# A change to a kernel

A Trainium2 kernel in raw Bass. Each change is traced through the code before it is run; then its result is given, and at the end why.

## The inputs

From the reference program:

~~~python
kernel_name = 'mk_perceiver_d1_seqx_r8_4dff60'
~~~

The reference program's inputs, by name, type and shape:

~~~text
x: float32 [64, 64, 128]
ctx_1024: float32 [64, 128, 128]
L0_xattn_Wq: float32 [128, 128]
L0_xattn_bq: float32 [128]
L0_xattn_Wk: float32 [128, 128]
L0_xattn_bk: float32 [128]
L0_xattn_Wv: float32 [128, 128]
L0_xattn_bv: float32 [128]
L0_xattn_Wo: float32 [128, 128]
L0_xattn_bo: float32 [128]
L0_xattn_gamma: float32 [128]
L0_xattn_beta: float32 [128]
L0_attn_Wq: float32 [128, 128]
L0_attn_bq: float32 [128]
L0_attn_Wk: float32 [128, 128]
L0_attn_bk: float32 [128]
L0_attn_Wv: float32 [128, 128]
L0_attn_bv: float32 [128]
L0_attn_Wo: float32 [128, 128]
L0_attn_bo: float32 [128]
L0_ffn_shared_w1: float32 [512, 128]
L0_ffn_shared_w2: float32 [128, 512]
L0_ffn_experts_w1: float32 [8, 512, 128]
L0_ffn_experts_w2: float32 [8, 128, 512]
L0_ffn_gate_w: float32 [8, 128]
~~~

## The kernel

This version passes the check below. Parts that the changes do not touch are left out, as marked.

~~~python
import numpy as np
import concourse.bass as bass
from concourse import mybir
from contextlib import ExitStack
F32 = mybir.dt.float32
F16 = mybir.dt.float16
BF16 = mybir.dt.bfloat16
U32 = mybir.dt.uint32
I32 = mybir.dt.int32
ALU = mybir.AluOpType
ACT = mybir.ActivationFunctionType
AX = mybir.AxisListType
B, S, SK, D = 64, 64, 128, 128
HEADS = 16
HD = D // HEADS
P = 128
EPS = 1e-5
E, HID = 8, 512
XSCALE = float(HD) ** -0.5
ASCALE = float(D) ** -0.5
MASKED = -1e30
CONSTS = 57
NT = B * S // P
HALVES = 16
PAIRS = 2
CB = 4
GROUPS = 4
JH = 4
UNITS = PAIRS * GROUPS
VW = 2 * HD + 1
NE = E + 1
CH = HID // P
RING = 4
GT = 4
FG = NT // GT
EARLY = 3
BEFORE = 6
BT = 2
BR = BT * P
U_N = GT * P
BU = CH // 2
T = B * S
REGION = T + BR
ROW = D + 2
BLOCKS = -(-((2 * T + E * (BR - 1)) // BR) // 8) * 8
LB = 8
N0 = BEFORE * CH
N1 = N0 + BLOCKS * BU
NU = N1 + (FG - BEFORE) * CH
NOWHERE = 1 << 20
ROWS = ["xbq", "xbk", "xbv", "xbo", "abq", "abk", "abv", "abo", "gamma", "beta"]
MATS = ["xWq", "xWk", "xWv", "xWo", "aWq", "aWk", "aWv", "aWo"]
MISC = [("xnT", 0, 1, 0), ("lg", 0, 0, 0), ("qk", 0, -2, 1),
        ("v2", 1, -2, 0), ("s", 1, -2, 1),
        ("q", 2, 1, 0), ("oT", 2, -1, 1),
        ("ctxT", 3, 1, 0), ("y", 3, -1, 1),
        ("k", 4, 1, 0), ("rank", 4, 0, 0), ("pT", 4, -2, 1),
        ("v", 5, 1, 1), ("av", 5, -2, 0),
        ("x2T", 6, -3, 1), ("z", 6, -2, 0),
        ("x1T", 7, -1, 1)]
ONCE = ("lg", "rank")
GATE_STEPS = 9
PARTS = ((0, NT - 8), (NT - 8, NT))
PART_STEP = HALVES - 1
SENT = {PART_STEP: (0, 0, 0, 0, 0, 0, 1, 1), PART_STEP + 1: (2, 2, 2, 1, 0, 0, 3, 0), PART_STEP + 2: (0, 0, 4, 4, 4, 3, 0, 0)}
assert PARTS[0][1] <= 2 * (PART_STEP - 3)
WEIGHTS_FROM = HALVES * 8 + 2
LAG = 2
ON_POOL = (1, 4, 6)
WSCALE = 256.0
SLOT_OF = {n: s for n, s, _, _ in MISC}
def valid(h):
    return not isinstance(h, int) or 0 <= h < HALVES
def runs(name, h):
    return valid(h) and (name not in ONCE or isinstance(h, int) and h == PART_STEP)
def need(eng, sem, value):
    if not isinstance(value, int) or value > 0:
        eng.wait_ge(sem, value)
def perceiver(nc, x, ctx, mats, rows, sw1, sw2, ew1, ew2, gate_w, out):
    es = ExitStack()
    with es:
        def sb(name, shape, dt=F32):
            return es.enter_context(nc.sbuf_tensor(name, shape, dt))
        def sem(name):
            return es.enter_context(nc.semaphore(name))
        attention = ExitStack()
        def asb(name, shape, dt=F32):
            return attention.enter_context(nc.sbuf_tensor(name, shape, dt))
        x_all = sb("x_all", [P, NT, D])
        x2T_hi = sb("x2T_hi", [P, NT * P], F16)
        x2T_lo = sb("x2T_lo", [P, NT * P], F16)
        rows_of = sb("rows_of", [P, NT, 2, ROW])
        ident = sb("ident", [P, P])
        neg_ident = sb("neg_ident", [P, P], BF16)
        ones_row = sb("ones_row", [1, P])
        head_sel = sb("head_sel", [P, GROUPS, JH])
        head_mask = sb("head_mask", [P, JH])
        causal = sb("causal", [P, P])
        minus_half = sb("minus_half", [P, 2])
        eps2 = sb("eps2", [P, 2])
        scratch = sb("scratch", [P, 8])
        row_in = sb("row_in", [len(ROWS), D])
        row1 = sb("row1", [1, 4, D])
        vec = sb("vec", [P, len(ROWS) + E])
        bcast = sb("bcast", [P, 4, D])
# ... lines 106 to 110 left out
        before = sb("before", [P, P], F16)
# ... lines 112 to 119 left out
        wait_mark = sb("wait_mark", [P, 1])
        w_in = sb("w_in", [P, 4, CH, P])
        W1_hi = sb("W1_hi", [P, NE * HID], F16)
        W1_lo = sb("W1_lo", [P, NE * HID], F16)
# ... lines 124 to 157 left out
        WT = asb("WT", [P, len(MATS), D])
# ... lines 159 to 177 left out
        OT = asb("OT", [P, 2 * P])
# ... lines 179 to 186 left out
        QT = asb("QT", [P, 2 * P])
        KT = asb("KT", [P, 2 * P])
# ... lines 189 to 196 left out
        AT = asb("AT", [P, 2 * P])
# ... lines 198 to 206 left out
        listed = nc.dram_tensor("listed", (E * REGION + BR, ROW), F32).ap()
        results = nc.dram_tensor("results", (2 * T, D), F32).ap()
        bank = [es.enter_context(nc.psum_tensor(f"bank{n}", [P, 512], F32)) for n in range(8)]
# ... lines 210 to 213 left out
        XB = {n: X_ps[b] for n, _, _, b in MISC}
# ... lines 215 to 225 left out
        ev = {n: sem(f"ev_{n}") for n in SLOT_OF}
# ... lines 227 to 232 left out
        LN = ["x", "y", "x1", "x2"]
# ... lines 234 to 245 left out
        picked, placed, padded = sem("picked"), sem("placed"), sem("padded")
        table, tables_ready = sem("table"), sem("tables_ready")
        row_step, rows_full, block_seen = sem("row_step"), sem("rows_full"), sem("block_seen")
        listed_done = sem("listed_done")
# ... lines 250 to 259 left out
        def two_tiles(h):
            return slice(2 * h, 2 * h + 2) if isinstance(h, int) else bass.ds(h * 2, 2)
        def one_tile(h, t):
            return slice(2 * h + t, 2 * h + t + 1) if isinstance(h, int) else bass.ds(h * 2 + t, 1)
        def half_cols(h):
            return slice(2 * P * h, 2 * P * (h + 1)) if isinstance(h, int) else bass.ds(h * (2 * P), 2 * P)
        def most_steps(eng, step):
            for h in range(-2, 4):
                step(h, h % 2)
            with eng.Fori(2, (HALVES - 2) // 2) as i:
                step(i * 2, 0)
                step(i * 2 + 1, 1)
            for h in range(HALVES - 2, HALVES + 2):
                step(h, h % 2)
        def beside(h, s):
            return s if isinstance(h, int) and h == PART_STEP else None
        def weights_at(h, s):
            n = h * UNITS + s - WEIGHTS_FROM if isinstance(h, int) else -1
            slots = (HALVES + 2) * UNITS - WEIGHTS_FROM
            twice = 2 * NE - slots
            if not 0 <= n < slots:
                return range(0)
            n2 = n - (slots - twice)
            return range(n, n + 1) if n2 < 0 else range(slots - twice + 2 * n2, slots - twice + 2 * n2 + 2)
        def low_of(h, s):
            if s in ON_POOL:
                return p_lo_pool, h * len(ON_POOL) + ON_POOL.index(s) + 1
            others = [n for n in range(UNITS) if n not in ON_POOL]
            return p_lo_dve, h * len(others) + others.index(s) + 1
        def low_part(eng, h, s):
            eng.wait_ge(p_hi_done, UNITS * h + s + 1)
            need(eng, v_done, UNITS * h + s - 3)
            eng.tensor_tensor(p_lo[:, s % 4, :], p32[:, s % 2, :], p_hi[:, s % 4, :],
                              ALU.subtract).then_inc(low_of(h, s)[0], 1)
        def bank_free(eng, name, h):
            at = [n for n, *_ in MISC].index(name)
            own = MISC[at][3]
            for back in list(range(at - 1, -1, -1)) + list(range(len(MISC) - 1, at, -1)):
                n, _, rel, b = MISC[back]
                hh = h + rel - (1 if back > at else 0)
                if b == own and runs(n, hh):
                    eng.wait_ge(ev[n], 1 if n in ONCE else (hh + 1) * (2 if n == "z" else 1))
                    return
        def one(n):
            return slice(n, n + 1) if isinstance(n, int) else bass.ds(n, 1)
        @block.sync
        def _(sp):
            for n, m in enumerate(mats):
                sp.dma_start(mat_in[:, n, :], m).then_inc(mats_in, 16)
            def load(h, r):
                tiles = two_tiles(h)
                batches = slice(CB * h, CB * h + CB) if isinstance(h, int) else bass.ds(h * CB, CB)
                need(sp, x_in, 16 * h)
                sp.dma_start(x_all[:, tiles, :], x_v[:, tiles, :]).then_inc(x_in, 16)
                need(sp, mm["ctxT"], h - 1)
                need(sp, ctx_loaded, 16 * h)
                sp.dma_start(ctx_in[:, r, :, :],
                             ctx_v[:, batches, :]).then_inc(ctx_loaded, 16)
# ... lines 318 to 339 left out
            def fetch(i):
                for b in range(LB):
                    need(sp, scattered[b % RING], i * (32 * LB // RING) + 32 * (b // RING - 1))
                    first = sp.value_load(row0[0:1, one(i * LB + b)], min_val=0, max_val=E * REGION)
                    sp.dma_start(xrow[b][:, :, :], listed[bass.ds(first, BR), :].rearrange("(a p) d -> p a d", p=P)
                                 ).then_inc(loaded[b], 16)
# ... lines 346 to 356 left out
            for g in range(FG):
                tiles = slice(g * GT, g * GT + GT)
                sp.wait_ge(routed_added, g + 1)
                if g >= BEFORE:
                    sp.wait_ge(y_done, BEFORE + BLOCKS + g - BEFORE + 1)
                sp.dma_start(out_v[:, tiles, :], x_all[:, tiles, :]).then_inc(stored, 16)
            sp.wait_ge(stored, 16 * FG)
        @block.gpsimd
        def _(pool):
# ... lines 366 to 409 left out
            def root(n, h):
                i = LN.index(n)
                pool.wait_ge(stat[n], h * 4 + 4)
                need(pool, normed[n], h * 2)
                pool.tensor_tensor(vpe[:, i, :], mv[:, i, :, 1], eps2[:, :], ALU.add).then_inc(vpe_done[n], 1)
                pool.wait_ge(vpe_done[n], h + 1)
                pool.tensor_tensor(rstd[:, i, :], vpe[:, i, :], minus_half[:, :], ALU.pow).then_inc(rstd_done[n], 1)
            def send(part, m):
                t0, t1 = PARTS[part]
                n, t = m // (t1 - t0), t0 + m % (t1 - t0)
                if m == 0:
                    pool.wait_ge(rows_full, t1 // 2)
                if t == t0:
                    pool.wait_ge(placed, 2 * part + 1 + n)
                pool.indirect_dma_start(out=listed[:, :], out_offset=bass.IndirectOffsetOnAxis(ap=row_no[:, n, t:t + 1], axis=0),
                                        in_=rows_of[:, t, n, :], in_offset=None).then_inc(listed_done, 16)
            sent = [0]
            def step(h, r):
                for s in range(UNITS):
                    for m in range(SENT[h][s] if isinstance(h, int) and h in SENT else 0):
                        send(0, sent[0])
                        sent[0] += 1
                    back, hb = (s - 1) % UNITS, h if s else h - 1
                    if back in ON_POOL and valid(hb):
                        low_part(pool, hb, back)
                    if s == 2 and valid(h + 2):
                        root("x", h + 2)
                    if s == 3 and valid(h + 1):
                        pool.wait_ge(q_ready, h + 2)
                        pool.wait_ge(ev["q"], h + 2)
                        need(pool, qm_lo_ready, h + 1)
                        pool.tensor_tensor(q_lo[:, :], q32[:, :], q_hi[:, :], ALU.subtract).then_inc(qlo_full, 1)
                        pool.wait_ge(qlo_full, h + 2)
                        need(pool, t_done, UNITS * h)
                        pool.tensor_tensor(qm_lo[1 - r][:, :, :, :],
                                           q_lo[:, :].rearrange("p (b q) -> p b q", q=S).unsqueeze(2).broadcast_to([P, CB, JH, S]),
                                           head_mask[:, :].unsqueeze(1).unsqueeze(3).broadcast_to([P, CB, JH, S]),
                                           ALU.mult).then_inc(qm_lo_ready, 1)
                    if s == 4 and valid(h - 1):
                        root("y", h - 1)
                        pool.wait_ge(normed["y"], (h - 1) * 2 + 2)
                        pool.tensor_tensor(yg[:, :, :], yn[:, :, :],
                                           bcast[:, 2:3, :].broadcast_to([P, 2, D]), ALU.mult).then_inc(yg_done, 1)
                        pool.wait_ge(yg_done, h)
                        pool.wait_ge(xb_done, h)
                        need(pool, x2_done, (h - 2) * 2)
                        need(pool, normed["x1"], (h - 2) * 2)
                        pool.tensor_tensor(x1[1 - r][:, :, :], yg[:, :, :], xb[:, :, :], ALU.add).then_inc(x1_done, 1)
                    if s == 5 and valid(h - 1):
                        root("x1", h - 1)
                        pool.wait_ge(x1_done, h)
                        pool.tensor_tensor(x1b[1 - r][:, :, :], x1[1 - r][:, :, :],
                                           bcast[:, 1:2, :].broadcast_to([P, 2, D]), ALU.add).then_inc(x1b_done, 1)
                    if s == 0 and valid(h - 3):
                        root("x2", h - 3)
                    if s == 7 and valid(h):
                        pool.wait_ge(x_in, (h + 1) * 16)
                        need(pool, x1_done, h)
                        pool.tensor_tensor(xb[:, :, :], x_all[:, two_tiles(h), :],
                                           bcast[:, 3:4, :].broadcast_to([P, 2, D]), ALU.add).then_inc(xb_done, 1)
# ... lines 470 to 476 left out
            def scatter(i):
                for b in range(LB):
                    pool.wait_ge(y_done, i * LB + BEFORE + b + 1)
                    need(pool, block_seen, i * LB + b)
                    pool.tensor_tensor(wait_mark[:, :], eps2[:, 0:1], eps2[:, 0:1], ALU.add).then_inc(block_seen, 1)
                    for t in range(BT):
                        pool.indirect_dma_start(out=results[:, :],
                                                out_offset=bass.IndirectOffsetOnAxis(ap=xrow[b][:, t, D:D + 1].bitcast(U32), axis=0),
                                                in_=y_sb[b % RING][:, t, :], in_offset=None,
                                                bounds_check=2 * T - 1, oob_is_err=False).then_inc(scattered[b % RING], 16)
# ... lines 487 to 494 left out
        def _(act):
# ... lines 496 to 507 left out
            def col(name):
                n = ROWS.index(name)
                return vec[:, n:n + 1]
            def weights_hi(n):
                act.wait_ge(wt_pe, n + 1)
                dst = (W1_hi, W2_hi)[n % 2]
                act.activation(dst[:, n // 2 * HID:n // 2 * HID + HID], W_ps[n % 4][:, :], ACT.Copy, scale=WSCALE).then_inc(wt_hi, 1)
            def second_weight(part):
                tiles = slice(*PARTS[part])
                act.wait_ge(gate_step, GATE_STEPS * part + 1)
                act.activation(gtmp[:, tiles], g12[:, tiles, 0], ACT.Exp).then_inc(gate_exp, 1)
            def evacuate(name, h, dst, src, func=ACT.Copy, **kw):
                act.wait_ge(mm[name], h + 1)
                act.activation(dst, src, func, **kw).then_inc(ev[name], 1)
            def step(h, r):
                a, b, c, d = h + 1, h - 1, h - 2, h - 3
                for s in range(UNITS):
# ... lines 525 to 544 left out
                    if s == 1 and valid(c):
                        need(act, mm["av"], c)
                        evacuate("v2", c, V2[:, :, :], XB["v2"][:, 0:2 * P])
                    if s == 2 and valid(a):
                        act.wait_ge(mm["q"], a + 1)
                        need(act, qm_lo_ready, a)
                        need(act, qm_hi_ready, JH * a)
                        act.activation(q32[:, :], XB["q"][:, 0:2 * P], ACT.Identity, bias=col("xbq")).then_inc(q_ready, 1)
                        act.activation(q_hi[:, :], XB["q"][:, 0:2 * P], ACT.Identity,
                                       bias=col("xbq")).then_inc(ev["q"], 1)
                    if s == 2 and valid(b):
                        need(act, mm["y"], b)
                        evacuate("oT", b, OT[:, :], XB["oT"][:, 0:2 * P])
                    if s == 3 and valid(a):
                        need(act, mm["v"], a)
                        evacuate("ctxT", a, cT[:, :], XB["ctxT"][:, :])
                    if s == 3 and valid(c):
                        act.wait_ge(nbias_done, c + 1)
                        need(act, mm["pT"], c)
                        for t in range(2):
                            act.activation(P2[:, t, :], sm[:, t, :], ACT.Exp, bias=nbias[:, t:t + 1], scale=ASCALE,
                                           accum_out=rs[:, t:t + 1]).then_inc(p2_done, 1)
                    if s == 3 and valid(d):
                        act.wait_ge(normed["x2"], 2 * d + 2)
                        for t in range(2):
                            last = act.activation(rows_of[:, one_tile(d, t), :, 0:D].rearrange("p t n d -> p (t n) d"),
                                                  x2n[:, t:t + 1, :].broadcast_to([P, 2, D]), ACT.Copy)
                        last.then_inc(rows_full, 1)
                    if s == 4 and valid(a):
                        act.wait_ge(mm["k"], a + 1)
                        need(act, t_done, UNITS * (a - 1))
                        act.activation(k_hi[1 - r][:, :], XB["k"][:, :], ACT.Identity, bias=col("xbk")).then_inc(k_hi_ready, 1)
                    if s == 4 and valid(c):
                        need(act, mm["av"], c)
                        evacuate("pT", c, P2T[:, :], XB["pT"][:, 0:2 * P])
                    if s == 5 and valid(a):
                        act.wait_ge(mm["v"], a + 1)
                        need(act, v_done, UNITS * (a - 1))
                        act.activation(V_hi[1 - r][:, :, 0:2 * HD], XB["v"][:, :].rearrange("p (n w) -> p n w", w=2 * HD),
                                       ACT.Copy).then_inc(v_hi_ready, 1)
                    if s == 5 and valid(c):
                        need(act, mm["z"], c)
                        evacuate("av", c, AT[:, :], XB["av"][:, 0:2 * P])
                    if s == 6 and valid(d):
                        act.wait_ge(mm["x2T"], d + 1)
                        act.activation(x2T_hi[:, half_cols(d)], XB["x2T"][:, 0:2 * P], ACT.Copy).then_inc(x2T_hi_done, 1)
                    if s == 7 and valid(b):
                        need(act, mm["v2"], b)
                        evacuate("x1T", b, x1T_sb[:, :], XB["x1T"][:, 0:2 * P])
                    if beside(h, s) == 2:
                        second_weight(0)
                    for n in weights_at(h, s):
                        weights_hi(n)
            def unit(n, k):
                act.wait_ge(u_done, n + 1)
                need(act, hlo_done, n - RING + 1)
                act.activation(h32[k % RING][:, :], U_ps[k % RING][:, :], ACT.Silu, scale=1.0 / WSCALE).then_inc(silu_done, 1)
                act.wait_ge(silu_done, n + 1)
                need(act, d_done, n - RING + 1)
                act.activation(h_hi[k % RING][:, :], h32[k % RING][:, :], ACT.Copy).then_inc(hhi_done, 1)
            def block_in(j, b):
                act.wait_ge(xT_pe, j + 1)
                if not isinstance(j, int) or j > 1:
                    act.wait_ge(u_done, j * BU + (N0 - 2 * BU + BU))
                act.activation(xT_hi[b % 2][:, :], X_ps[b % 2][:, 0:BR], ACT.Copy).then_inc(xT_hi_done, 1)
            def routed(i, end):
                for b in range(LB):
                    for q in range(BU):
                        unit(i * (LB * BU) + N0 + b * BU + q, b * BU + q)
                        if q == 0 and not (end and b == LB - 1):
                            block_in(i * LB + b + 1, b + 1)
            most_steps(act, step)
            for n in range(EARLY * CH):
                unit(n, n)
            step(HALVES + 2, 0)
            second_weight(1)
            for n in range(EARLY * CH, N0):
                unit(n, n)
                if n == N0 - BU:
                    block_in(0, 0)
            routed(0, False)
            with act.Fori(1, BLOCKS // LB - 1) as i:
                routed(i, False)
            routed(BLOCKS // LB - 1, True)
            for n in range(N1, NU):
                unit(n, n)
        @block.vector
        def _(dve):
            dve.wait_ge(consts_pool, CONSTS)
            dve.tensor_reduce(head_mask[:, :], head_sel[:, :, :].rearrange("p a j -> p j a"), AX.X,
                              ALU.add).then_inc(setup_dve, 1)
            dve.tensor_scalar(neg_ident[:, :], ident[:, :], -1.0, None, ALU.mult).then_inc(setup_dve, 1)
            dve.wait_ge(setup_ev, 3)
            dve.tensor_scalar(gate_hi[:, :], gateT, WSCALE, None, ALU.mult).then_inc(gate_split, 1)
            dve.wait_ge(gate_split, 1)
            dve.scalar_tensor_tensor(gate_lo[:, :], gateT, WSCALE, gate_hi[:, :], ALU.mult, ALU.subtract).then_inc(gate_split, 1)
            dve.wait_ge(setup_ev, 4)
            dve.wait_ge(setup_pe, 5)
            dve.tensor_tensor(bcast[:, 0:2, :], bcast[:, 0:2, :],
                              X_ps[0][:, 0:2 * D].rearrange("p (n d) -> p n d", d=D), ALU.add).then_inc(setup_dve, 1)
            def statistics(n, h, src):
                i = LN.index(n)
                need(dve, normed[n], h * 2)
                dve.memset(scratch[:, 2 * i:2 * i + 1], 0.0)
                for t in range(2):
                    dve.bn_stats(st[:, i, t, :], src[:, t, :]).then_inc(stat[n], 1)
                dve.wait_ge(stat[n], h * 4 + 2)
                dve.memset(scratch[:, 2 * i + 1:2 * i + 2], 0.0)
                for t in range(2):
                    dve.bn_aggr(mv[:, i, t, :], st[:, i, t, :]).then_inc(stat[n], 1)
            def normalise(n, h, src, dst):
                i = LN.index(n)
                dve.wait_ge(rstd_done[n], h + 1)
                dve.wait_ge(stat[n], h * 4 + 4)
                for t in range(2):
                    dve.tensor_scalar(dst[:, t, :], src[:, t, :], mv[:, i, t, 0:1], rstd[:, i, t:t + 1],
                                      ALU.subtract, ALU.mult).then_inc(normed[n], 1)
            def weights_lo(n):
                dve.wait_ge(wt_hi, n + 1)
                part = slice(n // 2 * HID, n // 2 * HID + HID)
                dve.scalar_tensor_tensor((W1_lo, W2_lo)[n % 2][:, part], W_ps[n % 4][:, :], WSCALE, (W1_hi, W2_hi)[n % 2][:, part],
                                         ALU.mult, ALU.subtract).then_inc(wt_lo, 1)
            def route(part, stage):
                t0, t1 = PARTS[part]
                nt = t1 - t0
                tiles = slice(t0, t1)
                base = GATE_STEPS * part
                logs = 2 * (PARTS[0][1] - PARTS[0][0]) * part
                if stage == 0:
                    dve.wait_ge(mm["lg"], part + 1)
                    dve.tensor_scalar(lg[:, tiles, :], G_ps[:, t0 * E:t1 * E].rearrange("p (t e) -> p t e", e=E),
                                      1.0 / WSCALE, None, ALU.mult).then_inc(ev["lg"], 1)
                    dve.wait_ge(ev["lg"], part + 1)
                    for t in range(t0, t1):
                        dve.max(top[:, t, :], lg[:, t, :]).then_inc(lg_ev, 1)
                if stage == 1:
                    dve.wait_ge(lg_ev, logs + nt)
                    dve.tensor_tensor(g12[:, tiles, 0], top[:, tiles, 1], top[:, tiles, 0], ALU.subtract).then_inc(gate_step, 1)
                    for t in range(t0, t1):
                        dve.max_index(idx[:, t, :], top[:, t, :], lg[:, t, :]).then_inc(lg_ev, 1)
                    dve.wait_ge(lg_ev, logs + 2 * nt)
                    dve.tensor_copy(idxf[:, tiles, :], idx[:, tiles, 0:2]).then_inc(gate_step, 1)
                if stage == 2:
                    dve.wait_ge(gate_exp, part + 1)
                    dve.tensor_scalar(g12[:, tiles, 1], gtmp[:, tiles], 1.0, None, ALU.add).then_inc(gate_step, 1)
                    dve.wait_ge(gate_step, base + 3)
                    dve.reciprocal(g12[:, tiles, 0], g12[:, tiles, 1]).then_inc(gate_step, 1)
                    dve.wait_ge(gate_step, base + 4)
                    dve.tensor_tensor(g12[:, tiles, 1], g12[:, tiles, 0], gtmp[:, tiles], ALU.mult).then_inc(gate_step, 1)
# ... lines 694 to 706 left out
                if stage == 5:
                    dve.wait_ge(mm["rank"], part + 1)
                    dve.tensor_tensor(row_at[:, tiles, :], R_ps[:, t0 * E:t1 * E].rearrange("p (t e) -> p t e", e=E),
                                      region[:, :].unsqueeze(1).broadcast_to([P, nt, E]), ALU.add).then_inc(ev["rank"], 1)
                    if part == 1:
                        dve.tensor_copy(load[:, :], R_ps[0:1, NT * E:NT * E + E]).then_inc(table, 1)
                    dve.wait_ge(ev["rank"], part + 1)
                    for n in range(2):
                        need(dve, row_step, 4 * part + 2 * n)
# ... lines 716 to 734 left out
            def step(h, r):
                a, b, c, d = h + 1, h - 1, h - 2, h - 3
                for s in range(UNITS):
# ... lines 738 to 746 left out
                    back, hb = (s - 1) % UNITS, h if s else h - 1
                    if back not in ON_POOL and valid(hb):
                        low_part(dve, hb, back)
                    if s == 1 and valid(c):
# ... lines 751 to 795 left out
                    if s == 5 and valid(a):
                        dve.wait_ge(v_hi_ready, a + 1)
                        dve.tensor_tensor(V_lo[1 - r][:, :, 0:2 * HD], XB["v"][:, :].rearrange("p (n w) -> p n w", w=2 * HD),
                                          V_hi[1 - r][:, :, 0:2 * HD], ALU.subtract).then_inc(ev["v"], 1)
                    if s == 5 and valid(b):
                        dve.wait_ge(x1_done, b + 1)
                        statistics("x1", b, x1[1 - r])
                    if s == 6 and valid(b):
                        need(dve, mm["x1T"], b)
                        normalise("x1", b, x1[1 - r], x1n)
                    if s == 6 and valid(d):
                        dve.wait_ge(x2T_hi_done, d + 1)
                        dve.tensor_tensor(x2T_lo[:, half_cols(d)], XB["x2T"][:, 0:2 * P],
                                          x2T_hi[:, half_cols(d)], ALU.subtract).then_inc(ev["x2T"], 1)
                    if s == 6 and valid(c):
                        dve.wait_ge(mm["z"], c + 1)
                        dve.wait_ge(rrs_done, c + 1)
                        dve.wait_ge(x1b_done, c + 1)
                        for t in range(2):
                            last = dve.scalar_tensor_tensor(x_all[:, one_tile(c, t), :].rearrange("p t d -> p (t d)"),
                                                            XB["z"][:, t * P:t * P + P],
                                                            rrs[:, t:t + 1], x1b[r][:, t, :], ALU.mult, ALU.add)
                            last.then_inc(x2_done, 1)
                    if s == 7 and valid(h + 2):
                        dve.wait_ge(mm["xnT"], h + 2)
                        normalise("x", h + 2, x_all[:, two_tiles(h + 2), :], xn)
                    if s == 7 and valid(c):
                        dve.wait_ge(x2_done, 2 * c + 2)
                        statistics("x2", c, x_all[:, two_tiles(c), :])
                    if beside(h, s) is not None and s < 6:
                        route(0, s)
                    for n in weights_at(h, s):
                        weights_lo(n)
            def unit(n, k):
                dve.wait_ge(hhi_done, n + 1)
                need(dve, d_done, n - RING + 1)
                dve.tensor_tensor(h_lo[k % RING][:, :], h32[k % RING][:, :], h_hi[k % RING][:, :],
                                  ALU.subtract).then_inc(hlo_done, 1)
            def block_in(j, b):
                dve.wait_ge(xT_hi_done, j + 1)
                dve.tensor_tensor(xT_lo[b % 2][:, :], X_ps[b % 2][:, 0:BR], xT_hi[b % 2][:, :],
                                  ALU.subtract).then_inc(xT_lo_done, 1)
            def block_out(i, b):
                dve.wait_ge(d_done, i * (LB * BU) + N0 + b * BU + BU)
                need(dve, scattered[b % RING], i * (32 * LB // RING) + 32 * (b // RING))
                for t in range(BT):
                    last = dve.tensor_scalar(y_sb[b % RING][:, t, :], Y_ps[b % 2][:, t * D:t * D + D],
                                             xrow[b][:, t, D + 1:D + 2], None, ALU.mult)
                last.then_inc(y_done, 1)
            def shared_out(g):
                dve.wait_ge(d_done, (g + 1) * CH if g < BEFORE else N1 + (g - BEFORE + 1) * CH)
                tiles = x_all[:, g * GT:g * GT + GT, :]
                dve.scalar_tensor_tensor(tiles, Y_ps[g % 2][:, :].rearrange("p (t d) -> p t d", d=D), 1.0 / WSCALE, tiles,
                                         ALU.mult, ALU.add).then_inc(y_done, 1)
            def routed_in(g):
                buf = yt[g % 2]
                if g % 2 == 0:
                    dve.wait_ge(yt_summed, g // 2 + 1)
                else:
                    dve.wait_ge(yt_loaded[1], 32 * (g // 2 + 1))
                    dve.tensor_tensor(buf[:, 0, :, :], buf[:, 0, :, :], buf[:, 1, :, :], ALU.add).then_inc(odd_summed, 1)
                    dve.wait_ge(odd_summed, g // 2 + 1)
                dve.wait_ge(y_done, g + 1 + (BLOCKS if g >= BEFORE else 0))
                tiles = x_all[:, g * GT:g * GT + GT, :]
                dve.tensor_tensor(tiles, tiles, buf[:, 0, :, :], ALU.add).then_inc(routed_added, 1)
            def routed(i, first, end):
                for b in range(LB):
                    for q in range(BU):
                        unit(i * (LB * BU) + N0 + b * BU + q, b * BU + q)
                        if q == 0:
                            if not (end and b == LB - 1):
                                block_in(i * LB + b + 1, b + 1)
                            if first and b == 0:
                                shared_out(BEFORE - 1)
                            else:
                                block_out(i if b else i - 1, (b - 1) % LB)
            def shared_before(first, end):
                for n in range(first, end):
                    unit(n, n)
                    if n == N0 - BU:
                        block_in(0, 0)
                    if n % CH == 0 and n > 0:
                        shared_out(n // CH - 1)
            most_steps(dve, step)
            shared_before(0, EARLY * CH)
            step(HALVES + 2, 0)
            for stage in range(6):
                route(1, stage)
            dve.wait_ge(table, 1)
            dve.tensor_tensor(fill[:, :, :], load[:, :].unsqueeze(2).broadcast_to([1, E, T // BR]),
                              fills[:, :].unsqueeze(1).broadcast_to([1, E, T // BR]), ALU.is_gt).then_inc(table, 1)
            dve.tensor_tensor(pad0[:, :], load[:, :], region[0:1, :], ALU.add).then_inc(tables_ready, 1)
            dve.wait_ge(table, 2)
            dve.tensor_reduce(nblocks[:, :], fill[:, :, :], AX.X, ALU.add).then_inc(table, 1)
            dve.wait_ge(table, 3)
            dve.tensor_tensor(t88[:, :, :], nblocks[:, :].unsqueeze(1).broadcast_to([1, E, E]), upto[:, :, :],
                              ALU.mult).then_inc(table, 1)
            dve.wait_ge(table, 4)
            dve.tensor_reduce(last_block[:, :], t88[:, :, :], AX.X, ALU.add).then_inc(table, 1)
            dve.wait_ge(table, 5)
            dve.tensor_tensor(passed[:, :, :], block_no[:, :].unsqueeze(2).broadcast_to([1, BLOCKS + 1, E]),
                              last_block[:, :].unsqueeze(1).broadcast_to([1, BLOCKS + 1, E]), ALU.is_ge).then_inc(table, 1)
            dve.wait_ge(table, 6)
            dve.tensor_reduce(b_exp[:, :], passed[:, :, :], AX.X, ALU.add).then_inc(table, 1)
            dve.tensor_tensor(t408[:, :, :], passed[:, :, :], nblocks[:, :].unsqueeze(1).broadcast_to([1, BLOCKS + 1, E]),
                              ALU.mult).then_inc(table, 1)
            dve.wait_ge(table, 8)
            dve.tensor_reduce(b_first[:, :], t408[:, :, :], AX.X, ALU.add).then_inc(table, 1)
            dve.tensor_scalar(w_col[:, :], b_exp[:, :], float(HID), None, ALU.mult).then_inc(tables_ready, 1)
            dve.wait_ge(table, 9)
            dve.tensor_tensor(b_row[:, :], block_no[:, :], b_first[:, :], ALU.subtract).then_inc(table, 1)
            dve.wait_ge(table, 10)
            dve.tensor_scalar(b_first[:, :], b_exp[:, :], float(REGION), None, ALU.mult).then_inc(table, 1)
            dve.wait_ge(table, 11)
            dve.scalar_tensor_tensor(b_row[:, :], b_row[:, :], float(BR), b_first[:, :], ALU.mult, ALU.add).then_inc(table, 1)
            dve.wait_ge(table, 12)
            dve.tensor_scalar(row0[:, :], b_row[:, :], float(E * REGION), None, ALU.min).then_inc(tables_ready, 1)
            shared_before(EARLY * CH, N0)
            routed(0, True, False)
            with dve.Fori(1, BLOCKS // LB - 1) as i:
                routed(i, False, False)
            routed(BLOCKS // LB - 1, False, True)
            adds = {N1 + CH + 1: (0, 1), N1 + CH + 2: (2, 3), N1 + CH + 3: (4, 5, 6)}
            for n in range(N1, NU):
                unit(n, n)
                if n == N1:
                    block_out(BLOCKS // LB - 1, LB - 1)
                elif (n - N1) % CH == 0:
                    shared_out(BEFORE + (n - N1) // CH - 1)
                for g in adds.get(n, ()):
                    routed_in(g)
            shared_out(FG - 1)
            routed_in(FG - 1)
        @block.tensor
        def _(pe):
            pe.wait_ge(consts_pool, CONSTS)
            pe.wait_ge(mats_in, 16 * len(MATS))
            for n in range(2):
                for m in range(4):
                    last = pe.transpose(X_ps[n][:, m * P:m * P + P], mat_in[:, 4 * n + m, :], ident[:, :])
                last.then_inc(setup_pe, 1)
            pe.wait_ge(rows_in, 16 * (len(ROWS) + 4))
            pe.wait_ge(gate_loaded, 16)
            pe.wait_ge(setup_ev, 1)
            nv = len(ROWS)
            pe.transpose(X_ps[0][:, 0:nv], row_in[:, :], ident[0:nv, 0:nv])
            pe.transpose(X_ps[0][:, nv:nv + E], gate_in[:, :], ident[0:E, 0:E]).then_inc(setup_pe, 1)
            pe.wait_ge(setup_ev, 2)
            pe.matmul(X_ps[1][:, :], ones_row[:, :], row1[:, :, :], start=True, stop=True).then_inc(setup_pe, 1)
            pe.wait_ge(setup_ev, 3)
            for n, (bv, wo) in enumerate((("xbv", "xWo"), ("abv", "aWo"))):
                c = ROWS.index(bv)
                last = pe.matmul(X_ps[0][:, n * D:n * D + D], vec[:, c:c + 1].broadcast_to([P, P]),
                                 WT[:, MATS.index(wo), :], start=True, stop=True)
            last.then_inc(setup_pe, 1)
            pe.wait_ge(setup_ev, 4)
            pe.wait_ge(setup_dve, 3)
            def W(name):
                return WT[:, MATS.index(name), :]
            def shared_bank(name, h):
                x = XB[name]
                if name == "xnT":
                    pe.wait_ge(normed["x"], 2 * h + 2)
                    for t in range(2):
                        last = pe.transpose(x[:, t * P:t * P + P], xn[:, t, :], ident[:, :])
                if name == "ctxT":
                    pe.wait_ge(ctx_loaded, 16 * h + 16)
                    for b in range(CB):
                        last = pe.transpose(x[:, b * P:b * P + P], ctx_in[:, parity["a"], b, :], ident[:, :])
                if name == "q":
                    pe.wait_ge(ev["xnT"], h + 1)
                    last = pe.matmul(x[:, 0:2 * P], W("xWq"), xnT_sb[:, :], start=True, stop=True)
                if name == "k":
                    pe.wait_ge(ev["ctxT"], h + 1)
                    last = pe.matmul(x[:, :], W("xWk"), cT[:, :], start=True, stop=True)
                if name == "v":
                    for b in range(CB):
                        last = pe.matmul(x[:, b * D:b * D + D], cT[:, b * SK:b * SK + SK], W("xWv"), start=True, stop=True)
                if name == "oT":
                    pe.wait_ge(norm_done, 2 * h + 2)
                    for t in range(2):
                        last = pe.transpose(x[:, t * P:t * P + P],
                                            O_tok[:, t, :, :, :].rearrange("p t o d -> p (t o d)"), ident[:, :])
                if name == "y":
                    pe.wait_ge(ev["oT"], h + 1)
                    for t in range(2):
                        last = pe.matmul(x[:, t * D:t * D + D], OT[:, t * P:t * P + P], W("xWo"), start=True, stop=True)
                if name == "x1T":
                    pe.wait_ge(normed["x1"], 2 * h + 2)
                    for t in range(2):
                        last = pe.transpose(x[:, t * P:t * P + P], x1n[:, t, :], ident[:, :])
# ... lines 987 to 1017 left out
            def logits(part):
                for t in range(*PARTS[part]):
                    for n, (xx, g) in enumerate(((x2T_hi, gate_hi), (x2T_hi, gate_lo), (x2T_lo, gate_hi))):
                        last = pe.matmul(G_ps[:, t * E:t * E + E], xx[:, t * P:t * P + P], g[:, :],
                                         start=(n == 0), stop=(n == 2))
                last.then_inc(mm["lg"], 1)
            def ranks(part):
# ... lines 1025 to 1032 left out
                if part == 1:
                    pe.matmul(R_ps[:, t0 * E:t1 * E], ones16[:, :], per_tile[:, 0:1, :].broadcast_to([P, t1 - t0, E]),
                              start=False, stop=True)
                    for n in range(2):
                        last = pe.matmul(R_ps[:, NT * E:NT * E + E], ones16[:, :], per_tile[:, n, :],
                                         start=(n == 0), stop=(n == 1))
                last.then_inc(mm["rank"], 1)
            def weights(n):
                pe.wait_ge(w_loaded[n % 4], 16 * (n // 4 + 1))
                need(pe, wt_lo, n - 3)
                if n < 4:
                    pe.wait_ge(max_done, UNITS * HALVES)
                    pe.wait_ge(norm_done, PAIRS * HALVES)
                for c in range(CH):
                    last = pe.transpose(W_ps[n % 4][:, c * P:c * P + P], w_in[:, n % 4, c, :], ident[:, :])
                last.then_inc(wt_pe, 1)
            def step(h, r):
                parity["a"] = 1 - r
                for s in range(UNITS):
# ... lines 1052 to 1104 left out
                        last.then_inc(v_done, 1)
                    for name, slot, rel, _ in MISC:
                        if slot == s and runs(name, h + rel):
                            bank_free(pe, name, h)
                            if name == "lg":
                                pe.wait_ge(gate_split, 2)
                                pe.wait_ge(ev["x2T"], PARTS[0][1] // 2)
                                logits(0)
                            elif name == "rank":
                                ranks(0)
                            else:
                                shared_bank(name, h + rel)
                    for n in weights_at(h, s):
                        weights(n)
            def up(n, k, w, xx, width):
                need(pe, silu_done, n - RING + 1)
                for c in range(U_N // width):
                    for m, (ww, part) in enumerate(((W1_hi, 0), (W1_hi, 1), (W1_lo, 0))):
                        last = pe.matmul(U_ps[k % RING][:, c * width:c * width + width], ww[:, w(c)], xx[part],
                                         start=(m == 0), stop=(m == 2))
                last.then_inc(u_done, 1)
            def down(n, k, w, y, width, first, end):
                pe.wait_ge(hhi_done, n + 1)
                pe.wait_ge(hlo_done, n + 1)
                chunks, tiles = U_N // width, width // P
                for c in range(chunks):
                    for t in range(tiles):
                        cols = slice(c * width + t * P, c * width + t * P + P)
                        for m, (hh, ww) in enumerate(((h_hi, W2_hi), (h_hi, W2_lo), (h_lo, W2_hi))):
                            last = pe.matmul(y[:, t * D:t * D + D], hh[k % RING][:, cols], ww[:, w(c)],
                                             start=(first and c == 0 and t == 0 and m == 0),
                                             stop=(end and c == chunks - 1 and t == tiles - 1 and m == 2))
                last.then_inc(d_done, 1)
            def shared_up(n):
                g, c = (n // CH) if n < N0 else BEFORE + (n - N1) // CH, n % CH
                tokens = slice(g * GT * P, (g + 1) * GT * P)
                up(n, n, lambda _: slice(E * HID + c * P, E * HID + c * P + P), (x2T_hi[:, tokens], x2T_lo[:, tokens]), U_N)
            def shared_down(n):
                g, c = (n // CH) if n < N0 else BEFORE + (n - N1) // CH, n % CH
                if c == 0:
                    need(pe, y_done, g - 1 + (BLOCKS if n >= N1 else 0))
                down(n, n, lambda _: slice(E * HID + c * P, E * HID + c * P + P), Y_ps[g % 2], U_N, c == 0, c == CH - 1)
            def block_rows(j, b, i):
                need(pe, xT_lo_done, j - 1)
                pe.wait_ge(loaded[b % LB], (i + b // LB) * 16 + 16)
                for t in range(BT):
                    last = pe.transpose(X_ps[b % 2][:, t * P:t * P + P], xrow[b % LB][:, t, 0:D], ident[:, :])
                last.then_inc(xT_pe, 1)
            def weights_of(j):
                return pe.value_load(w_col[0:1, one(j)], min_val=0, max_val=E * HID)
            def routed_up(i, b, q, col):
                j = i * LB + b
                if q == 0:
                    pe.wait_ge(xT_hi_done, j + 1)
                    pe.wait_ge(xT_lo_done, j + 1)
                up(i * (LB * BU) + N0 + b * BU + q, b * BU + q, lambda c: bass.ds(col + (q * BU + c) * P, P),
                   (xT_hi[b % 2][:, :], xT_lo[b % 2][:, :]), BR)
            def routed_down(i, b, q, col):
                if q == 0:
                    pe.wait_ge(y_done, i * LB + BEFORE + b - 1)
                down(i * (LB * BU) + N0 + b * BU + q, b * BU + q, lambda c: bass.ds(col + (q * BU + c) * P, P),
                     Y_ps[b % 2], BR, q == 0, q == BU - 1)
            def routed(i, end):
                col = weights_of(i * LB)
                for b in range(LB):
                    final = end and b == LB - 1
                    ahead = None if final else weights_of(i * LB + b + 1)
                    for q in range(BU):
                        if final:
                            shared_up(N1 + q)
                        else:
                            routed_up(i, b + 1, q, ahead)
                        if q == 0 and not (end and b >= LB - 2):
                            block_rows(i * LB + b + 2, b + 2, i)
                        routed_down(i, b, q, col)
                    col = ahead
            def shared_before(first, end):
                for n in range(first, end):
                    if n < N0 - BU:
                        shared_up(n + BU)
                    else:
                        if n == N0 - BU:
                            pe.wait_ge(tables_ready, 2)
                            ahead = weights_of(0)
                        routed_up(0, 0, n - (N0 - BU), ahead)
                    if n == N0 - 2 * BU:
                        pe.wait_ge(table, 1)
                        pe.wait_ge(ev["rank"], 2)
                        block_rows(0, 0, 0)
                    if n == N0 - BU:
                        block_rows(1, 1, 0)
                    shared_down(n)
            most_steps(pe, step)
            pe.wait_ge(exp_done, UNITS * HALVES)
            pe.wait_ge(wt_lo, 2 * NE)
            for n in range(BU):
                shared_up(n)
            shared_before(0, EARLY * CH)
            step(HALVES + 2, 0)
            for name in ("x2T", "x1T", "z"):
                pe.wait_ge(ev[name], HALVES)
            logits(1)
            ranks(1)
            shared_before(EARLY * CH, N0)
            routed(0, False)
            with pe.Fori(1, BLOCKS // LB - 1) as i:
                routed(i, False)
            routed(BLOCKS // LB - 1, True)
            for n in range(N1, NU):
                if n + BU < NU:
                    shared_up(n + BU)
                shared_down(n)
    return nc
_NAMES = {"xWq": "L0_xattn_Wq", "xWk": "L0_xattn_Wk", "xWv": "L0_xattn_Wv", "xWo": "L0_xattn_Wo",
          "aWq": "L0_attn_Wq", "aWk": "L0_attn_Wk", "aWv": "L0_attn_Wv", "aWo": "L0_attn_Wo",
          "xbq": "L0_xattn_bq", "xbk": "L0_xattn_bk", "xbv": "L0_xattn_bv", "xbo": "L0_xattn_bo",
          "abq": "L0_attn_bq", "abk": "L0_attn_bk", "abv": "L0_attn_bv", "abo": "L0_attn_bo",
          "gamma": "L0_xattn_gamma", "beta": "L0_xattn_beta"}
def kernel(**inputs):
    import concourse.bacc as bacc
    from concourse.bass_utils import run_bass_kernel_spmd
    nc = bacc.Bacc("TRN2", target_bir_lowering=False, num_devices=1)
    arrays, aps = {}, {}
    for name, a in inputs.items():
        a = np.ascontiguousarray(a)
        arrays["in_" + name] = a
        aps[name] = nc.dram_tensor("in_" + name, a.shape, mybir.dt.from_np(a.dtype), kind="ExternalInput").ap()
    out = nc.dram_tensor("out_0", (B, S, D), F32, kind="ExternalOutput").ap()
    perceiver(nc, aps["x"], aps["ctx_1024"], [aps[_NAMES[n]] for n in MATS], [aps[_NAMES[n]] for n in ROWS],
              aps["L0_ffn_shared_w1"], aps["L0_ffn_shared_w2"], aps["L0_ffn_experts_w1"],
              aps["L0_ffn_experts_w2"], aps["L0_ffn_gate_w"], out)
    r = run_bass_kernel_spmd(nc, [arrays], core_ids=[0])
    return r.results[0]["out_0"]
~~~

## The check

Each version is built for the chip and then run in the instruction-level simulator with its race detector on. The run must end, and the outputs must be finite and agree with the reference within bounds. A version can fail by a data race, a semaphore race, a deadlock, NaN or inf, wrong values, a read of memory that it has not written, or a refusal by the build. The simulator fills memory that was never written with NaN and refuses most reads of bytes that still belong to an earlier tile.

## Change 1, to the kernel above

~~~diff
--- before.py
+++ after.py
@@ -34,7 +34,7 @@
 GT = 4
 FG = NT // GT
 EARLY = 3
-BEFORE = 6
+BEFORE = 4
 BT = 2
 BR = BT * P
 U_N = GT * P
@@ -610,18 +610,18 @@
             def routed(i, end):
                 for b in range(LB):
                     for q in range(BU):
-                        unit(i * (LB * BU) + N0 + b * BU + q, b * BU + q)
                         if q == 0 and not (end and b == LB - 1):
                             block_in(i * LB + b + 1, b + 1)
+                        unit(i * (LB * BU) + N0 + b * BU + q, b * BU + q)
             most_steps(act, step)
             for n in range(EARLY * CH):
                 unit(n, n)
             step(HALVES + 2, 0)
             second_weight(1)
             for n in range(EARLY * CH, N0):
-                unit(n, n)
                 if n == N0 - BU:
                     block_in(0, 0)
+                unit(n, n)
             routed(0, False)
             with act.Fori(1, BLOCKS // LB - 1) as i:
                 routed(i, False)
@@ -861,19 +861,19 @@
             def routed(i, first, end):
                 for b in range(LB):
                     for q in range(BU):
+                        if q == 0 and not (end and b == LB - 1):
+                            block_in(i * LB + b + 1, b + 1)
                         unit(i * (LB * BU) + N0 + b * BU + q, b * BU + q)
                         if q == 0:
-                            if not (end and b == LB - 1):
-                                block_in(i * LB + b + 1, b + 1)
                             if first and b == 0:
                                 shared_out(BEFORE - 1)
                             else:
                                 block_out(i if b else i - 1, (b - 1) % LB)
             def shared_before(first, end):
                 for n in range(first, end):
-                    unit(n, n)
                     if n == N0 - BU:
                         block_in(0, 0)
+                    unit(n, n)
                     if n % CH == 0 and n > 0:
                         shared_out(n // CH - 1)
             most_steps(dve, step)
@@ -915,7 +915,8 @@
             with dve.Fori(1, BLOCKS // LB - 1) as i:
                 routed(i, False, False)
             routed(BLOCKS // LB - 1, False, True)
-            adds = {N1 + CH + 1: (0, 1), N1 + CH + 2: (2, 3), N1 + CH + 3: (4, 5, 6)}
+            adds = {N1 + CH + 1: (0,), N1 + CH + 2: (1,), N1 + CH + 3: (2,), N1 + 2 * CH: (3,), N1 + 2 * CH + 1: (4,),
+                    N1 + 2 * CH + 2: (5,), N1 + 3 * CH + 1: (6,)}
             for n in range(N1, NU):
                 unit(n, n)
                 if n == N1:
@@ -1170,16 +1171,22 @@
                     final = end and b == LB - 1
                     ahead = None if final else weights_of(i * LB + b + 1)
                     for q in range(BU):
+                        if q == 0 and not (end and b >= LB - 2):
+                            block_rows(i * LB + b + 2, b + 2, i)
                         if final:
                             shared_up(N1 + q)
                         else:
                             routed_up(i, b + 1, q, ahead)
-                        if q == 0 and not (end and b >= LB - 2):
-                            block_rows(i * LB + b + 2, b + 2, i)
                         routed_down(i, b, q, col)
                     col = ahead
             def shared_before(first, end):
                 for n in range(first, end):
+                    if n == N0 - 2 * BU:
+                        pe.wait_ge(table, 1)
+                        pe.wait_ge(ev["rank"], 2)
+                        block_rows(0, 0, 0)
+                    if n == N0 - BU:
+                        block_rows(1, 1, 0)
                     if n < N0 - BU:
                         shared_up(n + BU)
                     else:
@@ -1187,12 +1194,6 @@
                             pe.wait_ge(tables_ready, 2)
                             ahead = weights_of(0)
                         routed_up(0, 0, n - (N0 - BU), ahead)
-                    if n == N0 - 2 * BU:
-                        pe.wait_ge(table, 1)
-                        pe.wait_ge(ev["rank"], 2)
-                        block_rows(0, 0, 0)
-                    if n == N0 - BU:
-                        block_rows(1, 1, 0)
                     shared_down(n)
             most_steps(pe, step)
             pe.wait_ge(exp_done, UNITS * HALVES)
~~~

### Trace

1. The hunks in order.
- `BEFORE` 6→4: N0, N1, and the counts on `u_done`, `d_done`, `y_done` that are taken from them or from `BEFORE`.
- ACT: `block_in` ahead of `unit` in `routed` and before N0 (`xT_hi`, `X_ps`).
- DVE: the same move (`xT_lo`).
- `adds`: new times for `routed_in` (`yt`, `x_all`).
- PE `routed`: `block_rows` ahead of `routed_up`.
- PE `shared_before`: both `block_rows` and two waits ahead of the up part.

2. Constants. CH=4, BU=2, BR=256, FG=8, T=4096. BLOCKS: 10232 // 256 = 39, rounded up to a multiple of 8: 40. N0=16, N1=96, NU=112. EARLY*CH=12, equal to N0-2*BU. Does a special unit fall in the early loop? The first loop covers 0..11, the second 12..15; 12 and 14 both lie in the second. ACT's first loop has no `block_in`, and DVE's first `shared_before` tests n==14 only. Consistent.

3. Ring phases. 16%4=0 and 96%4=0, so `unit(n, n)` and `b * BU + q` address the same h and U slots. Y banks: shared group 3 uses Y_ps[1], block 0 Y_ps[0], block 39 Y_ps[1], group 4 Y_ps[0]. Block 0 waits `y_done` 4-1=3, meaning groups 0..2 are out. Group 4 waits 3+40=43: four groups and blocks 0..38, so bank 0 is free. Parity survives.

4. DVE outputs. At n=4, 8, 12 it runs shared_out(0), (1), (2). shared_out(3) comes in block 0 with `d_done` 16. At n=96 block_out waits 4*16+16+14+2=96. shared_out(4) at n=100 waits 100, (5) at 104, (6) at 108, (7) last waits 112. Counts match.

5. `adds`: 101→0, 102→1, 103→2, 104→3, 105→4, 106→5, 109→6, then 7 last. Could one ask for a future `y_done`? routed_in(4) waits 45, produced at 100; (5) waits 46, produced at 104; (6) waits 47, produced at 108. Groups 0..3 need at most 4. All precede on DVE, and order 0..7 keeps the `yt` alternation. Stores wait `routed_added` g+1 and, from g=4, `y_done` 45 upward.

6. PE entering n=12: it waits `table` 1, `ev["rank"]` 2 and `loaded[0]` before shared_up(14). Does their producer need unit 12? DVE runs route(1) and the table work through `tables_ready` 3 before `shared_before(EARLY * CH, N0)`; logits(1), ranks(1) and second_weight(1) also come before unit 12. The printed `fetch(0)` has no positive scattered wait for b=0. Its surroundings are left out, as is `ranks`. No printed cycle. X_ps reuse is covered: ev x2T, x1T, z at 16, then rank 2 and table 1 ahead of the transpose, still in that order after the move.

7. n=14: block_rows(1), whose `need` is 0, then routed_up(0,0,0) waits `xT_hi_done` 1 and `xT_lo_done` 1. ACT reaches block_in(0) after unit 13; up 13 was issued at PE n=11, and down 12 and 13 precede n=14. `xT_pe` 1 came at n=12. DVE follows after unit 13; its shared_out(2) needs `d_done` 12 only. Closed by PE's order.

8. Block 0: ACT's block_in(1) now precedes unit 16 and needs `xT_pe` 2, given at PE n=14 before up(16). PE in routed(0), b=0: block_rows(2) waits `xT_lo_done` 1, already seen; `loaded[2]` 16 depends on no unit from 12 on. Then routed_up(1) waits for counts 2, which ACT and DVE reach after unit 15. No circular wait.

9. Middle trip j. ACT's block_in(j+1) needs `u_done` 16+2j: both ups of block j-1, the last readers of xT_hi[(j+1)%2]. Those were issued in trip j-2. `xT_pe` j+2 came in trip j-1, ahead of up(j,0). Is xT_lo protected? DVE waits `xT_hi_done` j+2, which follows ACT's wait. block_rows(j+2) overwrites X_ps[j%2] only after `xT_lo_done` j+1; that subtraction is its last reader, itself after ACT's copy. The other bank serves block_in(j+1), so no bank is shared.

10. Does the earlier block_rows(j+2) starve? xrow reuse needs block j-6 scattered; DVE put that y out in trip j-5. At j=6 that is block 0, put out in trip 1. Good.

11. Last trips: b=6 and 7 skip block_rows (last block 39 transposed at b=5); block_in is skipped at b=7. At b=7 PE issues shared_up(96), (97), then n=96 issues 98. Unit 96 on ACT finds `u_done` 97. `xT_pe`, hi and lo all total 40.

12. Weighing. Every moved wait still has its producer earlier on the other queues, and counts with BEFORE=4 agree. The riskiest new access is the earlier transpose into X_ps[j%2], closed by `need(pe, xT_lo_done, j - 1)`. The left-out sync and Pool tails are the residual risk. The forecast is a pass.

Verdict before the run: it passes the check (chance of passing: 89 in 100).

### Result

The version passed the check.

## Why change 1 passed

A near version deadlocked:

~~~text
DeadlockException: Deadlock detected!
simulate(): machine quiescent with 36 timeline(s) still parked — deadlock:
  core 0 I-11243: parked on SemWait { wait: SyncWait { sync_type: semaphore, id: 199, ant_name: Some("hlo_done"), wait_mode: sem_ge_imm, wait_value: Some(105), wait_reg: None }, receive_overhead_ns: 29 }
  core 0 I-11388: parked on SemWait { wait: SyncWait { sync_type: semaphore, id: 96, ant_name: Some("barrier_Pool_Activation_PE_DVE_SP_gather"), wait_mode: sem_ge_imm, wai
~~~

From that version to this one (the hunks that bear on the fault; 6 others are left out):

~~~diff
--- before.py
+++ after.py
@@ -916,5 +916,6 @@
                 routed(i, False, False)
             routed(BLOCKS // LB - 1, False, True)
-            adds = {N1 + CH + 1: (0, 1), N1 + CH + 2: (2, 3), N1 + CH + 3: (4, 5, 6)}
+            adds = {N1 + CH + 1: (0,), N1 + CH + 2: (1,), N1 + CH + 3: (2,), N1 + 2 * CH: (3,), N1 + 2 * CH + 1: (4,),
+                    N1 + 2 * CH + 2: (5,), N1 + 3 * CH + 1: (6,)}
             for n in range(N1, NU):
                 unit(n, n)
~~~

`BEFORE = 4` leaves four shared groups after the routed blocks, so groups 4, 5 and 6 get their `shared_out` at n=100, 104 and 108 (N1=96). `routed_in(g)` waits `y_done` for `g + 1 + BLOCKS` when `g >= BEFORE`: 45, 46 and 47. The new `adds` calls them at 105, 106 and 109, each after its producer in DVE's own program, and that keeps the version right.

The near version kept `N1 + CH + 3: (4, 5, 6)`, which is n=103. There `routed_in(4)` is met, but `routed_in(5)` waits for 46, which only `shared_out(5)` at n=104 supplies, later on the same engine. DVE has then done `unit(103)`, so `hlo_done` stands at 104. PE's `down` for n=104 waits `hlo_done` 105, exactly the printed wait. I-11243 is likely that PE wait; the other parked entry is at a barrier of all engines, likely the closing one.

With `BEFORE = 6` the old table was safe: `routed_in(5)` needed 6, and `routed_in(6)` needed 47, supplied at n=108 before its call at n=111. The deciding rule comes from the code: a wait placed ahead of its only remaining increment in one engine's program cannot be met. The `block_in` and `block_rows` moves play no part in this deadlock.

The trace in hindsight. The forecast was right. Step 5 decided it: it asked whether `adds` could await a future `y_done`, and paired 45, 46, 47 with producers at n=100, 104, 108, the very pairing the near version breaks. Step 6 left open `ranks` and the surroundings of `fetch`, and step 12 the sync and Pool tails; the simulator run completing with correct outputs settles those for the simulator only. The chip is not run.

To carry over. When a change moves work from before a loop to after it, recompute every hand-written schedule table: each wait on the producing engine must come after that engine's own increment to the required count, under the new constant.
